# A change to a kernel

A Trainium2 kernel in raw Bass. Each change is traced through the code before it is run; then its result is given, and at the end why.

## The inputs

From the reference program:

~~~python
kernel_name = 'mk_cond_resid_d1_seqx_r2_324d77'
_drawn_inputs = setup_inputs
def setup_inputs(seed: int=0):
    np.random.seed(seed)
    _w = jnp.asarray
    def _rec_inputs():
        import jax
        import jax.numpy as jnp
        _rk = jax.random.key(seed)
        x = 7.22e-05 + 1 * jax.random.normal(jax.random.fold_in(_rk, 1), (16, 512, 1024), jnp.float32)
        _lenS = 512 - jax.random.randint(jax.random.fold_in(_rk, 7), (16,), 0, max(1, 512 // 4) + 1, jnp.int32)
        _lenS2 = 512 - jax.random.randint(jax.random.fold_in(_rk, 8), (16,), 0, max(1, 512 // 4) + 1, jnp.int32)
        cond_2048 = jax.random.bernoulli(jax.random.fold_in(_rk, 11), 0.5063, (16, 1024)).astype(jnp.float32)
        return (x, cond_2048)
    x, cond_2048 = _rec_inputs()
    def _L0_cond_setup():
        import jax, jax.numpy as jnp
        import numpy as np
        NH = 8
        NEG = -1e+30
        key = jax.random.key(seed)
        k1, k2, k3, k4 = jax.random.split(key, 4)
        B, D, T = (4, 512, 1024)
        x = jax.random.normal(k1, (B, D, T), dtype=jnp.float32)
        mask = jax.random.randint(k2, (B, T), 0, 2).astype(jnp.float32)
        lim = float(np.sqrt(6.0 / (D + D)))
        Wq = jax.random.uniform(k3, (D, D), dtype=jnp.float32, minval=-lim, maxval=lim)
        Wo = jax.random.uniform(k4, (D, D), dtype=jnp.float32, minval=-lim, maxval=lim)
        return {'x': x, 'mask': mask, 'Wq': Wq, 'Wo': Wo}
    _L0_cond_all = _L0_cond_setup()
    _L0_cond_in = {k: v for k, v in _L0_cond_all.items() if k in ('Wq', 'Wo')}
    del _L0_cond_all
    return {'x': x, 'cond_2048': cond_2048, 'L0_cond_Wq': _L0_cond_in['Wq'], 'L0_cond_Wo': _L0_cond_in['Wo']}
def setup_inputs(seed=0):
    import zlib
    import numpy as np
    out = dict(_drawn_inputs(seed))
    spreads = {}
    factors = {}
    for name, (base, spread) in spreads.items():
        noise = np.random.default_rng([zlib.crc32(name.encode()), seed]).standard_normal(out[name].shape)
        drawn = base * np.exp(spread * noise) if base else spread * noise
        out[name] = jnp.asarray(drawn.astype(out[name].dtype))
    for name, factor in factors.items():
        out[name] = (out[name] * factor).astype(out[name].dtype)
    return out
~~~

## The kernel

This version passes the check below. Parts that the changes do not touch are left out, as marked.

~~~python
from contextlib import ExitStack
import concourse.bass as bass
from concourse import mybir
P = 128
F32 = mybir.dt.float32
F32R = mybir.dt.float32r
BF16 = mybir.dt.bfloat16
F16 = mybir.dt.float16
I32 = mybir.dt.int32
ALU = mybir.AluOpType
ACT = mybir.ActivationFunctionType
AX = mybir.AxisListType
HEADS = 8
DK = 64
PAIRS = HEADS // 2
NEG = -1e30
SLOTS = 4
# ... lines 18 to 50 left out
STEPS_540 = [
    (0, ((0, 0, 270, 0), (1, 0, 242, 270))),
    (1, ((0, 270, 540, 0), (2, 0, 242, 270))),
    (None, ((4, 324, 540, 0),)),
    (2, ((1, 242, 540, 0), (3, 0, 176, 298))),
    (3, ((2, 242, 540, 0), (3, 176, 352, 298))),
# ... lines 57 to 84 stand in the diff
    (2, 0): [("gather", 0, 5), ("gather", 0, 6), ("scatter", -1, 0)], (2, 4): [("gather", 0, 7), ("gather", 0, 8)],
    (3, 0): [("gather", 0, 9), ("sum_tokens", 0, 5)], (3, 2): [("scatter", -1, 1)], (3, 4): [("scatter", -1, 2), ("sum_tokens", 0, 6)],
    (4, 0): [("sum_tokens", 0, 7), ("gather", 2, 0)], (4, 2): [("scatter", -1, 3)], (4, 4): [("sum_tokens", 0, 8), ("gather", 2, 1)],
# ... lines 88 to 90 left out
class Form:
    def __init__(self, name, NT, R, T, NP, NA, split, steps=()):
        self.name, self.NT, self.R, self.T = name, NT, R, T
# ... lines 94 to 103 left out
        self.in_place = bool(steps)
        self.SU = len(steps) if steps else 2 * NT
        pieces = [piece for _, group in steps for piece in group]
        self.spare_red = sum(len(steps[j][1]) for j in REDUCE_ORDER[:REDUCE_ORDER.index(SPARE) + 1]) if steps else 0
        self.max_ends = [max((i + 1 for i, piece in enumerate(piece for j in REDUCE_ORDER for piece in steps[j][1]) if piece[0] == k),
                             default=0) for k in range(NT)] if steps else []
        self.EU = len(pieces) if steps else 2 * NT
# ... lines 111 to 114 left out
    def rows(self, k):
        return self.RL if k == self.NTALL - 1 else self.R
def in_place_jobs(has_prev, has_next):
# ... lines 118 to 124 stand in the diff
            if has_prev or chunks is None or len(chunks) == 4:
                table[h, slot].append((0, name, arg, chunks))
# ... lines 127 to 138 stand in the diff
    return table
def misc_jobs(form, has_prev, has_next):
    NT = form.NT
    if form.in_place:
        return in_place_jobs(has_prev, has_next)
    table = {(h, k): [] for h in range(HEADS) for k in range(NT)}
    def whole(part, name, arg, at):
        table[at].append((part, name, arg, None))
    def in_chunks(name, arg, first, last):
        if first == last:
            table[first] += [(0, name, arg, (0, 1)), (1, name, arg, (2, 3))]
        else:
            table[first] += [(0, name, arg, (0,)), (1, name, arg, (1,))]
            table[last] += [(0, name, arg, (2,)), (1, name, arg, (3,))]
    if form.split:
        for h in range(HEADS):
            if h > 0 or has_prev:
                whole(1, "L", h - 1, (h, 2))
        for pair, places in V_STEPS.items():
            if pair < PAIRS or has_next:
                for i, (h, k, part) in enumerate(places):
                    whole(part, "V", (pair, i), (h, k))
        for first, last, name, arg in PAIR_STEPS:
            if (has_prev if name == "out" else name == "w" or arg[0] < PAIRS or has_next):
                in_chunks(name, arg, *(LAST_W_AT if name == "w" and not has_next else (first, last)))
# ... lines 164 to 173 left out
        for jobs in table.values():
# ... lines 175 to 195 left out
    for jobs in table.values():
        jobs.sort(key=lambda entry: entry[0])
    return table
def pool_jobs(form, has_prev, has_next, has_third):
    NT, NTAIL = form.NT, form.NTAIL
    table = {(h, k): [] for h in range(HEADS) for k in range(NT)}
    steps = list(table)
    if form.in_place:
        for at, jobs in IN_PLACE_POOL.items():
# ... lines 205 to 248 left out
def masked_at(form):
    return MASKED_AT if form.split else [(2, 4)]
def vector_jobs(form, has_prev, has_next):
    table = {(h, k, a): [] for h in range(HEADS) for k in range(form.NT) for a in range(2)}
    for h in range(HEADS):
        if h > 0 or has_prev:
            for quarter, at in enumerate(RECIPROCAL_AT if form.split else [(2, 1), (3, 0), (3, 1), (4, 0)]):
                table[(h, *at)].append(("reciprocal", quarter))
            for half, at in enumerate(SCALE_AT if form.split else [(4, 1), (4, 1)]):
                table[(h, *at)].append(("scale", half))
    if form.split:
        for at, pair in CTX_LOW_AT.items():
            if pair < PAIRS - 1 or has_prev:
                table[at].append(("ctx_low", pair))
        if not has_next:
            for k, at in enumerate(LAST_W_PART_AT):
                table[at].append(("w_part", k))
    return table
def front_jobs(form):
    if form.in_place:
        return ([("xT", k, -1) for k in range(form.NT)] + [("proj", (0, 0), 0), ("proj", (0, 1), 0)]
                + [("V", (0, 0), 0), ("V", (0, 1), 0), ("proj", (1, 0), 0), ("order", 1, 0), ("proj", (1, 1), 0)]
                + [("first", 0, 0)] + [("mT", (0, part), 0) for part in range(len(ROW_PARTS))])
    return ([("xT", k, -1) for k in range(form.NT)] + [("proj", (0, 0), 0), ("proj", (0, 1), 0)]
            + [("V", (0, 0), 0), ("V", (0, 1), 0), ("proj", (1, 0), 0)]
# ... lines 274 to 288 stand in the diff
        out = []
        for name, arg, back in jobs:
# ... lines 291 to 297 stand in the diff
    def give_table(table, ended):
        out, banks = {}, {}
        for step, jobs in table.items():
            out[step] = []
            for part, name, arg, chunks in jobs:
                before = None
                ends = chunks is None or chunks[-1] == 3
                if bankless(name):
# ... lines 306 to 312 stand in the diff
                    del banks[name, arg]
                out[step].append((part, name, arg, chunks, bank, before, ends))
        assert not banks
        return out, ended
    def one_later(ended):
        return [(bank, job and (job[0], job[1], job[2] - 1)) for bank, job in ended]
    front, ended = give_list(front_jobs(form), [(0, None), (1, None)])
    tables = []
    for b in range(batches):
        table, ended = give_table(misc_jobs(form, b > 0, b < batches - 1), ended if b == 0 else one_later(ended))
# ... lines 323 to 330 stand in the diff
def wait_alone(eng, sem, value, passed):
    if not isinstance(value, int) or value > 0:
        eng.wait_ge(sem, value)
        eng.sem_inc(passed, 1)
def attention_kernel(nc, x_rows, mask_t, wq, wqT, woT, out_rows, B, T, D):
    KD = D // P
# ... lines 337 to 339 left out
    SCALE = float(DK) ** -0.5
    with ExitStack() as ctx:
# ... lines 342 to 347 left out
        ST = [psum(f"scores{i}", [P, 512], F32) for i in range(3)]
        MX = [psum(f"max_scores{i}", [P, 512], F32) for i in range(2)]
# ... lines 350 to 365 left out
        wqT_loaded, loaded, mask_loaded, consts_made, iotas_made, consts_cast, mask_cast, counted, pos_step, pos_done, g_made, \
            g_kept, place_step, onehots_made, perm_made, idx_made, jidx_made, ops_cleared = sems.values()
# ... lines 368 to 371 left out
        exp_done, xT_kept, hi_done, v_kept = sem("exp_done"), sem("xT_kept"), sem("hi_done"), sem("v_kept")
# ... lines 373 to 377 left out
        ctx_done, xv_done, xsum_step, masks_made = sem("ctx_done"), sem("xv_done"), sem("xsum_step"), sem("masks_made")
# ... lines 379 to 499 left out
        def _(sp):
# ... lines 501 to 503 left out
            def body(f, t, plan):
                NT, R = f.NT, f.R
                def copy_operands(s, h):
                    slot, r0, stage = h % SLOTS, DK * (h % 2), (h // 2) % 2
# ... lines 508 to 536 left out
        def _(pool):
# ... lines 538 to 549 left out
            def body(f, t, plan):
# ... lines 551 to 580 left out
                def job(name, ahead, arg, b):
# ... lines 582 to 606 left out
                def add_tile(s, h, k):
# ... lines 608 to 614 left out
                    pool.wait_ge(exp_done, f.EU * s + f.tile_ends[k])
# ... lines 616 to 625 left out
                def batch(b, par, table, has_prev, has_next):
                    jobs = pool_jobs(f, has_prev, has_next, b + 2 < B)
# ... lines 628 to 653 left out
        def _(act):
            act.wait_ge(consts_made, 8)
            def body(f, t, plan):
# ... lines 657 to 681 left out
                def job(name, arg, bank, b, par):
# ... lines 683 to 711 left out
                    elif name == "V":
# ... lines 713 to 717 left out
                        nc.scalar.copy(t["V"][:R, g % 2, 4 * part:4 * part + n, :],
                                       MB[bank][:R, 0:n * P].rearrange("r (k c) -> r k c", k=n)).then_inc(v_kept, 1)
                def keep_sums(s, bank):
                    act.wait_ge(l_ready, s + 1)
                    at_least(act, ctx_done, s)
                    if f.in_place:
                        nc.scalar.activation(t["rsum"][:], MB[bank][:, 0:H], ACT.Ln, bias=tiny[:, 0:1]).then_inc(logs_done, 1)
                        act.wait_ge(logs_done, s + 1)
                        nc.scalar.activation(t["rsum"][:], t["rsum"][:], ACT.Exp, scale=-1.0).then_inc(rsum_done, 1)
                        return
                    nc.scalar.activation(t["rsum"][:], MB[bank][:, 0:H], ACT.Identity,
                                         bias=tiny[:, 0:1]).then_inc(rsum_done, 1)
                def row_part(h, part, s, bank):
                    act.wait_ge(mT_ready, 2 * s + part + 1)
                    at_least(act, s_ready, f.SU * (s - SLOTS + 1))
                    first, past = ROW_PARTS[part]
                    nc.scalar.copy(t["ops"][DK:DK + 1, h % SLOTS, OPX, R * first:R * past],
                                   MB[bank][0:1, 0:R * (past - first)]).then_inc(mrow_done, 1)
# ... lines 736 to 744 left out
                def ctx_high(b, pair):
                    act.wait_ge(ctx_done, HEADS * b + 2 * pair + 2)
# ... lines 747 to 765 left out
                for name, arg, bank, before in plan[0]:
# ... lines 767 to 770 left out
                    elif name not in ("order", "first"):
                        job(name, arg, bank, 0 if name in ("proj", "V") else -1, 1)
                    if f.split and (name, arg) == ("xT", NT - 1):
                        keep_G(1, MX[1])
                    if f.in_place and (name, arg) == ("V", (0, 0)):
                        keep_G(2, ST[1])
                    if f.in_place and (name, arg) == ("proj", (1, 0)):
                        keep_G(3, ST[2])
                if f.split and not f.in_place:
# ... lines 780 to 783 left out
                def exponentials(s, h, b, j, scores):
                    pieces = f.steps[j][1]
                    act.wait_ge(s_ready, f.SU * s + SCORE_ORDER.index(j) + 1)
                    for i, (k, q0, q1, c0) in enumerate(pieces):
# ... lines 788 to 791 left out
                        nc.scalar.activation(t["Pt"][:R, n % f.NP, q0:q1],
                                             scores[:R, c0:c0 + q1 - q0], ACT.Exp,
                                             bias=t["kbias"][:R, b, k:k + 1], scale=SCALE).then_inc(exp_done, 1)
                def batch_in_place(b, par, table, has_prev, has_next):
                    def finish(h, slot):
# ... lines 797 to 822 stand in the diff
                                elif has_prev:
# ... lines 824 to 832 stand in the diff
                        return
                    for h in range(HEADS):
                        s = HEADS * b + h
                        for k in range(NT):
# ... lines 837 to 844 left out
                            for half in range(2):
                                act.wait_ge(s_ready, 2 * n + half + 1)
                                nc.scalar.activation(t["Pt"][:R, (NT * s + k) % f.NP, half * H:half * H + H],
                                                     ST[(2 * (NT * h + k) + half) % 3][:R, 0:H], ACT.Exp,
                                                     bias=t["kbias"][:R, b, k:k + 1],
                                                     scale=SCALE).then_inc(exp_done, 1)
                            for part, name, arg, chunks, bank, before, ends in table[h, k]:
                                if not ends:
                                    continue
                                if name == "L":
                                    keep_sums(s - 1, bank)
                                elif name == "mT":
                                    max_row(arg, b, s + 1, bank)
                                elif name != "order":
                                    job(name, arg, bank, b, par)
                            if f.split and not has_prev and (h, k) in WO_HIGH_AT:
                                wo_high(WO_HIGH_AT.index((h, k)))
                            if f.split and (h, k) in CTX_HIGH_AT:
                                pair = CTX_HIGH_AT[h, k]
                                if pair < PAIRS - 1:
# ... lines 865 to 867 left out
                            if has_next and (h, k) in masked_at(f):
                                zero_masked(b + 1, masked_at(f).index((h, k)))
# ... lines 870 to 877 stand in the diff
            fitting_form(act, body)
        @block.vector
        def _(dve):
# ... lines 881 to 903 left out
            def body(f, t, plan):
# ... lines 905 to 986 left out
                def column_part(s, h, part):
                    first, past = ROW_PARTS[part]
                    dve.wait_ge(mx_red, f.EU * s + max(f.max_ends[first:past]))
# ... lines 990 to 994 left out
                def job(name, arg, bank, b, par, s):
# ... lines 996 to 1000 left out
                        nc.vector.tensor_tensor(t["L"][:, g % 2, cols], MB[bank][:, 0:H],
                                                t["H"][:, g % 2, cols].bitcast(F32), ALU.subtract).then_inc(lo_done, 1)
# ... lines 1003 to 1012 left out
                def reciprocal(s, quarter):
                    dve.wait_ge(rsum_done, s + 1)
                    cols = slice(H * quarter // 4, H * (quarter + 1) // 4)
                    nc.vector.reciprocal(t["rsum"][:, cols], t["rsum"][:, cols]).then_inc(recip_step, 1)
                def correct(s, bank):
                    dve.wait_ge(rsum_done, s + 1)
                    nc.vector.tensor_tensor(t["rtmp"][:], t["rsum"][:], MB[bank][:, 0:H], ALU.mult).then_inc(recip_step, 1)
                def normalize(s):
                    dve.wait_ge(recip_step, 2 * s + 1)
                    nc.vector.scalar_tensor_tensor(out=t["rsum"][:], in0=t["rtmp"][:], scalar=-2.0, in1=t["rsum"][:], op0=ALU.add,
                                                   op1=ALU.mult).then_inc(recip_step, 1)
                def ctx_low(b, pair):
                    dve.wait_ge(ctx_hi_done, PAIRS * b + pair + 1)
                    nc.vector.tensor_tensor(t["ctxT_lo"][:, pair, :], t["ctx"][:, pair % 2, :],
                                            t["ctxT"][:, pair, :].bitcast(F32), ALU.subtract).then_inc(ctx_lo_done, 1)
                def scale(s, h, b, par, half):
                    if half == 0:
                        dve.wait_ge(recip_step, (2 if f.in_place else 4) * (s + 1))
# ... lines 1031 to 1041 left out
                    if f.in_place:
# ... lines 1043 to 1045 left out
                        if half == 1:
                            last.then_inc(ctx_done, 1)
# ... lines 1048 to 1051 left out
                    if half == 1:
                        last.then_inc(ctx_done, 1)
                def alone(name, arg, b, par, h):
                    if name == "reciprocal":
                        reciprocal(HEADS * b + h, arg)
                    elif name == "scale":
                        if h < 0:
                            scale(HEADS * b + h, HEADS + h, b - 1, 1 - par, arg)
                        else:
                            scale(HEADS * b + h, h, b, par, arg)
                    elif name == "ctx_low":
                        ctx_low(b - 1 if arg == PAIRS - 1 else b, arg)
                    elif name == "w_part":
                        add_w_part(b, arg)
# ... lines 1066 to 1100 left out
                if f.in_place:
                    nc.vector.memset(t["mxp"][:, :, NT - 1, 2:3], -3e38).then_inc(pad_set, 1)
# ... lines 1103 to 1116 stand in the diff
                    if f.split and (name, arg) == ("xT", NT - 1):
                        move_tables()
                    if f.split and (name, arg) == ("proj", (0, 0)):
                        hot_tiles(t["late_hot_tile"])
                    if f.split and (name, arg) == ("proj", (0, 1)):
                        hot_row_of(1)
                if not f.in_place:
                    for m in range(2 * NT):
                        reduce_max(1, 1, m)
                def batch_in_place(b, par, table, has_prev, has_next):
                    def finish(h, slot, names):
# ... lines 1128 to 1134 stand in the diff
                        for j, step in enumerate(REDUCE_ORDER):
                            slot = SCORE_ORDER.index(step) + 1
                            if step != SPARE:
# ... lines 1138 to 1170 stand in the diff
                        return
                    extras = vector_jobs(f, has_prev, has_next)
                    late = []
                    for h in range(HEADS):
                        s = HEADS * b + h
                        for k in range(NT):
                            for a in range(2):
                                if h < HEADS - 2 or has_next:
                                    reduce_max(s + 2, h + 2, 2 * k + a)
                                done = [j for j in table[h, k] if j[1] in ("proj", "out", "xT", "order") and j[6]]
                                due = [j for j in done if j[0] == 0] if a == 1 else late
                                for part, name, arg, chunks, bank, before, ends in due:
                                    job(name, arg, bank, b, par, s - 1)
                                if a == 1:
                                    late = [j for j in done if j[0] == 1]
                                for name, arg in extras[h, k, a]:
                                    alone(name, arg, b, par, h - 1)
                                if f.split and not has_prev and a == 0 and (h, k) in HOT_ROW_AT:
                                    hot_row_of(2 + HOT_ROW_AT.index((h, k)))
                    assert not late
                def tail(jobs):
# ... lines 1192 to 1199 stand in the diff
                                alone("ctx_low", PAIRS - 1, B, B % 2, -1)
                    if f.split:
                        for k, bank in enumerate(MX + ST):
                            finish_last(k, bank)
                run_batches(dve, f, plan, batch, tail)
            fitting_form(dve, body)
        @block.tensor
        def _(pe):
# ... lines 1208 to 1216 left out
            def body(f, t, plan):
                NT, R, C, H, NTALL = f.NT, f.R, f.C, f.H, f.NTALL
                def order(b, bank, col):
# ... lines 1220 to 1263 left out
                def scores(s, s2, h, k):
# ... lines 1265 to 1268 left out
                    banks, count = [], 2 * NT * HEADS
# ... lines 1270 to 1279 left out
                def first_product(s, s4, h, j):
# ... lines 1281 to 1284 left out
                    at_least(pe, exp_done, f.EU * (s - 1) + f.step_ends[j])
# ... lines 1286 to 1300 left out
                def spare_piece(h, mb, both):
# ... lines 1302 to 1304 left out
                                            start=True, stop=not both)
                    if both:
# ... lines 1307 to 1317 stand in the diff
                                                    t["Pt"][:R, (NT * s + k) % f.NP, half_cols(half)],
                                                    start=(k == 0), stop=(k == NT - 1))
                        last.then_inc(pv_done, 1)
                def times_values(s, p, h, k):
                    if k == 0:
                        at_least(pe, ctx_done if f.split else ct_kept, s)
                        at_least(pe, v_kept, 2 * p + 2)
                        if f.split:
                            at_least(pe, mrow_done, min(s + 3, HEADS * B))
                    for half in range(2):
                        pe.wait_ge(exp_done, 2 * (NT * s + k) + half + 1)
                        last = nc.tensor.matmul(CT[DK * half:DK * half + DK, 0:H],
                                                t["V"][:R, (h // 2) % 2, k, DK * (h % 2):DK * (h % 2) + DK],
# ... lines 1331 to 1333 left out
                def bank_left(name, arg, b):
                    if name == "xT":
                        at_least(pe, xlo_done if f.split else xT_kept, NT * (b + 1) + arg + 1)
                    elif name == "xbar":
# ... lines 1338 to 1340 left out
                    elif name == "first":
# ... lines 1342 to 1370 left out
                def job(name, arg, bank, before, b, par, s, chunks=range(KD)):
# ... lines 1372 to 1398 left out
                    elif name == "proj":
                        g, half = arg
                        if chunks[0] == 0:
                            pe.wait_ge(xlo_done if f.split else xT_kept, NT * (b + g // PAIRS + 1))
# ... lines 1403 to 1407 left out
                    elif name == "V":
                        g, part = arg
                        pe.wait_ge(q_kept if f.keeps_q else lo_done, 2 * (PAIRS * b + g) + 2)
# ... lines 1411 to 1418 left out
                            last = nc.tensor.matmul(mb[:R, P * i:P * i + P], t["L"][:, g % 2, cols], identR[:],
                                                    start=False, stop=True)
                        last.then_inc(v_ready, 1)
                    elif name == "mT" and f.in_place:
                        first, past = ROW_PARTS[arg[1]]
# ... lines 1424 to 1428 left out
                    elif name == "mT":
                        pe.wait_ge(mcol_done, s + 1)
                        if f.split:
                            at_least(pe, ctx_done, s - 2)
# ... lines 1433 to 1435 left out
                    elif name == "L":
# ... lines 1437 to 1441 left out
                    elif name == "out":
                        if chunks[0] == 0:
                            pe.wait_ge(ctx_lo_done if f.split else ctx_done, (PAIRS if f.split else HEADS) * b)
# ... lines 1445 to 1452 left out
                for (name, arg, bank, before), (_, _, b) in zip(plan[0], front_jobs(f)):
                    if before:
                        bank_left(*before)
# ... lines 1456 to 1462 stand in the diff
                            pe.wait_ge(g_kept, 2)
                        for m in range(2 * NT):
# ... lines 1465 to 1471 stand in the diff
                        make_G(1, MX[1], (arg,))
                    if f.in_place and name in ("proj", "V") and arg[0] == 0:
                        make_G(2 + (name == "V"), ST[1 + (name == "V")], (2 * arg[1], 2 * arg[1] + 1))
                if not f.in_place:
# ... lines 1476 to 1483 left out
                def misc(jobs, b, par, s, part):
                    for at, name, arg, chunks, bank, before, ends in jobs:
                        if at == part and not (name == "L" and f.split):
                            job(name, arg, bank, before, b, par, s + 1 if name == "mT" else s - 1, chunks or range(KD))
                def batch_in_place(b, par, table, has_prev, has_next):
                    def run(h, slot):
                        for part, name, arg, chunks, bank, before, ends in table[h, slot]:
                            job(name, arg, bank, before, b, par, HEADS * b + (arg if name == "L" else arg[0] if name == "mT" else h),
                                chunks or range(KD))
                    for h in range(HEADS):
# ... lines 1494 to 1497 left out
                                first_product(s + 1, 2 * b + (h + 1) // SLOTS, h + 1, j)
                        for j in SCORE_ORDER[:5]:
# ... lines 1500 to 1510 stand in the diff
                        return
                    for h in range(HEADS):
                        s = HEADS * b + h
                        for k in range(NT):
# ... lines 1515 to 1521 left out
                            for at, name, arg, chunks, bank, before, ends in table[h, k]:
                                if name == "L" and f.split:
                                    job(name, arg, bank, before, b, par, s - 1)
                            for back, tile in f.values_at.get(k, ()):
                                if h >= back:
                                    times_values(s - back, PAIRS * b + (h - back) // 2, h - back, tile)
                                elif has_prev:
                                    times_values(s - 1, PAIRS * b - 1, HEADS - 1, tile)
                            misc(table[h, k], b, par, s, 1)
                def out_of_pairs(k, bank, pairs):
                    if pairs[0] == 0:
                        pe.wait_ge(ctx_lo_done, PAIRS * B - 1)
                        if bank in MX and not f.in_place:
                            pe.wait_ge(mx_red, 2 * NT * HEADS * B)
                        else:
                            pe.wait_ge(exp_done, f.EU * HEADS * B)
                    else:
                        pe.wait_ge(ctx_lo_done, PAIRS * B)
# ... lines 1540 to 1544 left out
                def tail(jobs):
                    def last_values():
                        for tiles in f.values_at.values():
                            for back, tile in tiles:
                                if back:
                                    times_values(HEADS * B - 1, PAIRS * B - 1, HEADS - 1, tile)
                    if not f.split:
                        last_values()
                        for name, arg, bank, before in jobs:
                            job(name, arg, bank, before, B, B % 2, HEADS * B - 1)
                        return
                    banks = MX + ST
# ... lines 1557 to 1563 stand in the diff
                    for k in range(NT):
                        if k > 2:
                            out_of_pairs(k, banks[k], range(3))
                        out_of_pairs(k, banks[k], range(3, 4))
                run_batches(pe, f, plan, batch, tail)
# ... lines 1569 to 1574 left out
    B, D, T = x.shape
# ... lines 1576 to 1590 left out
~~~

## The check

Each version is built for the chip and then run in the instruction-level simulator with its race detector on. The run must end, and the outputs must be finite and agree with the reference within bounds. A version can fail by a data race, a semaphore race, a deadlock, NaN or inf, wrong values, a read of memory that it has not written, or a refusal by the build. The simulator fills memory that was never written with NaN and refuses most reads of bytes that still belong to an earlier tile.

## Change 1, to the kernel above

~~~diff
--- before.py
+++ after.py
@@ -57,28 +57,29 @@
     (4, ((3, 352, 540, 324), (4, 0, 324, 0)))]
 SPARE = 2
 EXP_AND_LN = 6
-REDUCE_ORDER = (0, 1, 3, 2, 4, 5)
+REDUCE_ORDER = (0, 1, 2, 3, 4, 5)
 SCORE_ORDER = (0, 1, 3, 4, 5, 2)
 ROW_PARTS = ((0, 3), (3, 5))
 COLUMN_AFTER = {4: 0, 5: 1}
 IN_PLACE_JOBS = {
-    0: [(1, "proj", (1, 1), (0, 1)), (2, "proj", (1, 1), (2, 3)), (3, "proj", (2, 0), (0, 1)), (4, "proj", (2, 0), (2, 3)),
-        (5, "proj", (2, 1), (0, 1)), (6, "proj", (2, 1), (2, 3))],
-    1: [(1, "out", 0, (0,)), (2, "out", 0, (1,)), (3, "out", 0, (2,)), (4, "out", 0, (3,)), (5, "V", (1, 0), None),
-        (5, "proj", (3, 0), (0, 1)), (6, "V", (1, 1), None), (6, "proj", (3, 0), (2, 3))],
-    2: [(1, "out", 1, (0,)), (2, "out", 1, (1,)), (3, "out", 1, (2,)), (4, "out", 1, (3,)), (5, "out", 2, (0, 1)),
-        (6, "out", 2, (2, 3))],
-    3: [(1, "out", 3, (0,)), (2, "out", 3, (1,)), (3, "out", 3, (2,)), (4, "out", 3, (3,)), (5, "V", (2, 0), None),
-        (5, "proj", (3, 1), (0, 1)), (6, "V", (2, 1), None), (6, "proj", (3, 1), (2, 3))],
-    4: [(1, "out", 4, (0,)), (2, "out", 4, (1,)), (3, "out", 4, (2,)), (4, "out", 4, (3,)), (5, "xT", 0, None), (6, "xT", 1, None)],
-    5: [(1, "xT", 2, None), (2, "xT", 3, None), (3, "xT", 4, None), (4, "V", (3, 0), None), (5, "proj", (4, 0), (0, 1)),
-        (6, "V", (3, 1), None), (6, "proj", (4, 0), (2, 3))],
-    6: [(1, "proj", (4, 1), (0, 1)), (2, "proj", (4, 1), (2, 3)), (3, "proj", (5, 0), (0, 1)), (4, "proj", (5, 0), (2, 3)),
-        (5, "xbar", 0, None), (5, "V", (4, 0), None), (6, "V", (4, 1), None)],
-    7: [(1, "w", 0, (0,)), (2, "w", 0, (1,)), (3, "w", 0, (2,)), (4, "w", 0, (3,))]}
+    0: [(2, "V", (0, 0), None), (4, "V", (0, 1), None), (4, "proj", (1, 1), (0,)), (5, "proj", (1, 1), (1, 2)),
+        (6, "proj", (1, 1), (3,)), (6, "proj", (2, 0), (0,)), (7, "proj", (2, 0), (1, 2)), (8, "proj", (2, 0), (3,))],
+    1: [(2, "V", (1, 0), None), (4, "V", (1, 1), None), (4, "proj", (2, 1), (0,)), (5, "proj", (2, 1), (1, 2)),
+        (6, "proj", (2, 1), (3,)), (6, "out", 0, (0,)), (7, "out", 0, (1, 2)), (8, "out", 0, (3,))],
+    2: [(2, "out", 1, (0,)), (4, "out", 1, (1,)), (5, "out", 1, (2,)), (6, "out", 1, (3,)), (6, "out", 2, (0,)),
+        (7, "out", 2, (1, 2)), (8, "out", 2, (3,))],
+    3: [(2, "V", (2, 0), None), (4, "V", (2, 1), None), (4, "proj", (3, 0), (0,)), (5, "proj", (3, 0), (1, 2)),
+        (6, "proj", (3, 0), (3,)), (6, "out", 3, (0,)), (7, "out", 3, (1, 2)), (8, "out", 3, (3,))],
+    4: [(2, "proj", (3, 1), (0, 1)), (4, "proj", (3, 1), (2,)), (5, "proj", (3, 1), (3,)), (5, "out", 4, (0,)),
+        (6, "out", 4, (1,)), (7, "out", 4, (2,)), (8, "out", 4, (3,))],
+    5: [(2, "xT", 0, None), (4, "xT", 1, None), (5, "xT", 2, None), (6, "V", (3, 0), None), (6, "xT", 3, None),
+        (7, "V", (3, 1), None), (7, "xT", 4, None), (8, "xbar", 0, None)],
+    6: [(2, "proj", (4, 0), (0, 1)), (4, "proj", (4, 0), (2, 3)), (5, "proj", (4, 1), (0, 1)), (6, "proj", (4, 1), (2, 3)),
+        (7, "proj", (5, 0), (0, 1)), (8, "proj", (5, 0), (2, 3))],
+    7: [(2, "w", 0, (0,)), (4, "w", 0, (1,)), (5, "w", 0, (2,)), (6, "w", 0, (3,))]}
 IN_PLACE_ORDER_AT = [(1, 2), (1, 3), (1, 4), (1, 5), (1, 6), (2, 2), (2, 3), (2, 4), (2, 5), (3, 2), (3, 3), (3, 4), (3, 6), (4, 2)]
 IN_PLACE_HOT_ROW_AT = [(0, 0), (0, 2), (1, 2), (1, 3), (1, 4), (1, 5), (2, 0), (2, 2), (2, 3), (2, 4), (2, 5), (3, 2), (3, 3), (3, 4)]
-IN_PLACE_CTX_HIGH_AT = {0: 3, 4: 0, 5: 1, 6: 2}
+IN_PLACE_CTX_HIGH_AT = {1: 3, 5: 0, 6: 1, 7: 2}
 IN_PLACE_POOL = {
     (0, 0): [("add_w", -1, 0), ("add_w", -1, 1)], (0, 2): [("scatter", -1, 5)], (0, 4): [("add_w", -1, 2), ("scatter", -1, 6)],
     (1, 0): [("add_w", -1, 3), ("scatter", -1, 7)], (1, 2): [("add_w", -1, 4)], (1, 4): [("scatter", -1, 8), ("scatter", -1, 9)],
@@ -118,7 +119,7 @@
     table = {(h, slot): [] for h in range(HEADS) for slot in range(1, 9)}
     for h, jobs in IN_PLACE_JOBS.items():
         for slot, name, arg, chunks in jobs:
-            if name == "out" and not has_prev or name == "xT" and not has_next or arg == (1, 1) and not has_prev and name == "proj":
+            if name == "out" and not has_prev or name == "xT" and not has_next or not has_prev and (name, arg) in (("proj", (1, 1)), ("V", (0, 0)), ("V", (0, 1))):
                 continue
             if name in ("proj", "V") and arg[0] >= PAIRS and not has_next:
                 continue
@@ -127,12 +128,13 @@
             elif chunks[-1] == 3:
                 table[h, slot].append((0, name, arg, None))
         if h < HEADS - 1 or has_next:
-            table[h, 4].insert(0, (0, "first", h + 1, None))
+            table[h, 3].insert(0, (0, "first", h + 1, None))
         table[h, 2].insert(0, (0, "second", h, None))
         if h < HEADS - 1 or has_next:
-            table[h, 7].append((0, "mT", (h + 1, 0), None))
-            table[h, 8].append((0, "mT", (h + 1, 1), None))
-        table[h, 8].append((0, "L", h, None))
+            table[h, 7].insert(0, (0, "mT", (h + 1, 0), None))
+            table[h, 8].insert(0, (0, "mT", (h + 1, 1), None))
+        if h > 0 or has_prev:
+            table[h, 4].insert(0, (0, "L", h - 1, None))
     if not has_prev:
         for i, at in enumerate(IN_PLACE_ORDER_AT):
             table[at].append((0, "order", 2 + i, None))
@@ -274,15 +276,15 @@
             + ([("order", 1, 0)] if form.split else []) + [("proj", (1, 1), 0)]
             + [("proj", (2, 0), 0), ("mT", 0, 0)])
 def tail_jobs(form):
-    if form.in_place:
-        return []
     return [("L", -1, 0)] + ([] if form.split else [("out", k, 0) for k in range(form.NT)])
 def with_banks(form, batches):
     def bankless(name):
         return form.split and not form.in_place and name == "mT"
-    def give(name, arg, back, ended, busy):
-        bank = next(k for k, job in ended if k not in busy)
-        return bank, dict(ended)[bank]
+    def give(ended, busy, soon):
+        order = [k for k, job in ended if k not in busy]
+        jobs = dict(ended)
+        bank = order[-1] if soon and jobs[order[0]] and jobs[order[0]][0] == "L" else order[0]
+        return bank, jobs[bank]
     def end(bank, job, ended):
         return [entry for entry in ended if entry[0] != bank] + [(bank, job)]
     def give_list(jobs, ended):
@@ -291,7 +293,7 @@
             if bankless(name):
                 out.append((name, arg, None, None))
                 continue
-            bank, before = give(name, arg, back, ended, ())
+            bank, before = give(ended, (), False)
             ended = end(bank, (name, arg, back), ended)
             out.append((name, arg, bank, before))
         return out, ended
@@ -306,7 +308,7 @@
                     out[step].append((part, name, arg, chunks, None, None, True))
                     continue
                 if chunks is None or chunks[0] == 0:
-                    banks[name, arg], before = give(name, arg, 0, ended, banks.values())
+                    banks[name, arg], before = give(ended, banks.values(), form.in_place and step[1] in (4, 5))
                 bank = banks[name, arg]
                 if ends:
                     ended = end(bank, (name, arg, 0), ended)
@@ -323,8 +325,6 @@
         tables.append(table)
     tail, _ = give_list(tail_jobs(form), one_later(ended))
     return front, tables, tail
-def sums_bank_of(table, h=HEADS - 1):
-    return next(entry[4] for entry in table[h, 8] if entry[1] == "L")
 def at_least(eng, sem, value):
     if not isinstance(value, int) or value > 0:
         eng.wait_ge(sem, value)
@@ -797,26 +797,25 @@
                         for part, name, arg, chunks, bank, before, ends in table[h, slot]:
                             if not ends:
                                 continue
-                            if name == "mT":
+                            if name == "L":
+                                keep_sums(HEADS * b + arg, bank)
+                            elif name == "mT":
                                 row_part(arg[0], arg[1], HEADS * b + arg[0], bank)
-                            elif name not in ("L", "order", "first", "second"):
+                            elif name not in ("order", "first", "second"):
                                 job(name, arg, bank, b, par)
-                    sums_bank = sums_bank_of(plan[1][b - 1])
                     for h in range(HEADS):
                         s = HEADS * b + h
                         for j in range(len(f.steps)):
                             if j == SPARE:
                                 bank = next(entry[4] for entry in table[h, 2] if entry[1] == "second")
                             exponentials(s, h, b, j, MB[bank] if j == SPARE else S[f.steps[j][0]])
-                            if j == 0 and (h > 0 or has_prev):
-                                keep_sums(s - 1, sums_bank)
                             if j != SPARE:
                                 finish(h, SCORE_ORDER.index(j) + 1)
                             if j == 3 and has_next and 2 <= h < 2 + f.NA:
                                 zero_masked(b + 1, h - 2)
                             if not has_prev and h in (0, 1) and j in (1, 4):
                                 wo_high(2 * h + (j == 4))
-                            if j == 4 and h in IN_PLACE_CTX_HIGH_AT:
+                            if j == 1 and h in IN_PLACE_CTX_HIGH_AT:
                                 pair = IN_PLACE_CTX_HIGH_AT[h]
                                 if pair < PAIRS - 1:
                                     ctx_high(b, pair)
@@ -824,9 +823,6 @@
                                     ctx_high(b - 1, pair)
                         for slot in (6, 7, 8):
                             finish(h, slot)
-                        sums_bank = sums_bank_of(table, h)
-                    if not has_next:
-                        keep_sums(HEADS * B - 1, sums_bank)
                 def batch(b, par, table, has_prev, has_next):
                     if f.in_place:
                         batch_in_place(b, par, table, has_prev, has_next)
@@ -870,8 +866,7 @@
                 def tail(jobs):
                     if not f.split:
                         keep_ctx(HEADS * B - 1, HEADS - 1)
-                    if not f.in_place:
-                        keep_sums(HEADS * B - 1, jobs[0][2])
+                    keep_sums(HEADS * B - 1, jobs[0][2])
                     if f.split:
                         ctx_high(B - 1, PAIRS - 1)
                 run_batches(act, f, plan, batch, tail)
@@ -1103,14 +1098,14 @@
                 for name, arg, bank, before in plan[0]:
                     if name == "mT" and f.in_place:
                         if arg[1] == 0:
-                            for j in REDUCE_ORDER[4:]:
+                            for j in REDUCE_ORDER[3:]:
                                 reduce_step(0, 0, j, S[f.steps[j][0]])
                         column_part(0, 0, arg[1])
                     elif name == "mT":
                         for m in range(2 * NT):
                             reduce_max(0, 0, m)
                     elif name == "first":
-                        for j in REDUCE_ORDER[:3]:
+                        for j in REDUCE_ORDER[:2]:
                             reduce_step(0, 0, j, S[f.steps[j][0]])
                         reduce_step(0, 0, SPARE, MB[bank])
                     job(name, arg, bank, -1 if name == "xT" else 0, 1 if name == "xT" else 0, 0)
@@ -1128,7 +1123,6 @@
                         for part, name, arg, chunks, bank, before, ends in table[h, slot]:
                             if ends and name in names:
                                 job(name, arg, bank, b, par, 0)
-                    sums_bank = sums_bank_of(plan[1][b - 1])
                     for h in range(HEADS):
                         s = HEADS * b + h
                         ahead = h < HEADS - 1 or has_next
@@ -1138,33 +1132,29 @@
                                 finish(h, slot, ("out",))
                             if ahead:
                                 if step == SPARE:
-                                    bank = next(entry[4] for entry in table[h, 4] if entry[1] == "first")
+                                    bank = next(entry[4] for entry in table[h, 3] if entry[1] == "first")
                                 reduce_step(s + 1, h + 1, step, MB[bank] if step == SPARE else S[f.steps[step][0]])
                                 if step in COLUMN_AFTER:
                                     column_part(s + 1, h + 1, COLUMN_AFTER[step])
                             if step != SPARE:
                                 finish(h, slot, ("proj", "xT", "order"))
-                            if j == 0 and (h > 0 or has_prev):
-                                correct(s - 1, sums_bank)
+                            if j == 4 and (h > 0 or has_prev):
+                                correct(s - 1, next(entry[4] for entry in table[h, 4] if entry[1] == "L"))
+                            if j == 5 and (h > 0 or has_prev):
                                 normalize(s - 1)
                                 for half in range(2):
                                     alone("scale", half, b, par, h - 1)
                             if not has_prev and (h, j) in IN_PLACE_HOT_ROW_AT:
                                 hot_row_of(2 + IN_PLACE_HOT_ROW_AT.index((h, j)))
-                            if h in IN_PLACE_CTX_HIGH_AT and j == 5:
+                            if h in IN_PLACE_CTX_HIGH_AT and j == 2:
                                 pair = IN_PLACE_CTX_HIGH_AT[h]
                                 if pair < PAIRS - 1 or has_prev:
                                     alone("ctx_low", pair, b, par, h)
-                        finish(h, 6, ("proj", "out", "xT", "order"))
-                        sums_bank = sums_bank_of(table, h)
+                        for slot in (6, 7, 8):
+                            finish(h, slot, ("proj", "out", "xT", "order"))
                     if not has_next:
                         for k in range(NT):
                             alone("w_part", k, b, par, 0)
-                        correct(HEADS * B - 1, sums_bank)
-                        normalize(HEADS * B - 1)
-                        for half in range(2):
-                            alone("scale", half, B, B % 2, -1)
-                        alone("ctx_low", PAIRS - 1, B, B % 2, -1)
                 def batch(b, par, table, has_prev, has_next):
                     if f.in_place:
                         batch_in_place(b, par, table, has_prev, has_next)
@@ -1192,8 +1182,12 @@
                     for name, arg, bank, before in jobs:
                         job(name, arg, bank, B, B % 2, HEADS * B - 1)
                         if name == "L":
-                            for quarter in range(4):
-                                alone("reciprocal", quarter, B, B % 2, -1)
+                            if f.in_place:
+                                correct(HEADS * B - 1, bank)
+                                normalize(HEADS * B - 1)
+                            else:
+                                for quarter in range(4):
+                                    alone("reciprocal", quarter, B, B % 2, -1)
                             for half in range(2):
                                 alone("scale", half, B, B % 2, -1)
                             if f.split:
@@ -1307,11 +1301,13 @@
                         last = nc.tensor.matmul(mb[:R, c0:c0 + q1 - q0], ops[:, OPY, tile_cols(k)], ops[:, OPX, q0:q1],
                                                 start=False, stop=True)
                     last.then_inc(s_ready if both else mx_ready, 1)
-                def all_values(s, p, h):
-                    pe.wait_ge(v_kept, 2 * p + 2)
-                    at_least(pe, ctx_done, s)
-                    pe.wait_ge(exp_done, f.EU * (s + 1))
-                    for k in range(NT):
+                def values(s, tiles):
+                    h, p = s % HEADS, s // 2
+                    for k in tiles:
+                        if k == 0:
+                            pe.wait_ge(v_kept, 2 * p + 2)
+                            at_least(pe, ctx_done, s)
+                            pe.wait_ge(exp_done, f.EU * (s + 1))
                         for half in range(2):
                             last = nc.tensor.matmul(CT[DK * half:DK * half + DK, 0:H],
                                                     t["V"][:R, (h // 2) % 2, k, DK * (h % 2):DK * (h % 2) + DK],
@@ -1456,7 +1452,7 @@
                     if f.split and (name, arg) == ("proj", (0, 0)):
                         pe.wait_ge(wlo_done, 1)
                     if name == "mT" and f.in_place and arg[1] == 0:
-                        for j in REDUCE_ORDER[4:]:
+                        for j in REDUCE_ORDER[3:]:
                             first_product(0, 0, 0, j)
                     elif name == "mT" and not f.in_place:
                         if f.split:
@@ -1465,7 +1461,7 @@
                             max_scores(0, 0, 0, m)
                     if name == "first":
                         pe.wait_ge(g_kept, KD)
-                        for j in REDUCE_ORDER[:3]:
+                        for j in REDUCE_ORDER[:2]:
                             first_product(0, 0, 0, j)
                     job(name, arg, bank, None, b, b % 2, 0)
                     if f.split and name == "xT" and arg < KD:
@@ -1500,11 +1496,11 @@
                             second_product(s, h, j)
                         for slot, j in enumerate(SCORE_ORDER[:5], 1):
                             run(h, slot)
+                            if (h > 0 or has_prev) and slot <= 3:
+                                values(s - 1, ((0, 1), (2,), (3, 4))[slot - 1])
                             next_head(j)
-                        run(h, 6)
-                        run(h, 7)
-                        all_values(s, PAIRS * b + h // 2, h)
-                        run(h, 8)
+                        for slot in (6, 7, 8):
+                            run(h, slot)
                 def batch(b, par, table, has_prev, has_next):
                     if f.in_place:
                         batch_in_place(b, par, table, has_prev, has_next)
@@ -1557,7 +1553,9 @@
                     out_of_pairs(0, banks[0], range(3))
                     for name, arg, bank, before in jobs:
                         job(name, arg, bank, before, B, B % 2, HEADS * B - 1)
-                    if not f.in_place:
+                    if f.in_place:
+                        values(HEADS * B - 1, range(NT))
+                    else:
                         last_values()
                     for k in (1, 2):
                         out_of_pairs(k, banks[k], range(3))
~~~

### Trace

1. The hunks in order.
   - `REDUCE_ORDER` becomes (0,1,2,3,4,5). `IN_PLACE_JOBS` is rewritten, and V(0,·) of a batch moves into head 0. `IN_PLACE_CTX_HIGH_AT` becomes {1:3,5:0,6:1,7:2}.
   - `in_place_jobs`: skips V(0,·) when `not has_prev`, moves "first" to slot 3, puts "mT" at the head of slots 7 and 8, and moves "L" to slot 4 with arg h-1.
   - `tail_jobs` now returns an L. `give` gains `soon`. `sums_bank_of` goes.
   - ACT: `keep_sums` is driven by the table at slot 4, `ctx_high` runs at j == 1, and the tail keeps the last sums.
   - DVE: the front uses [3:] and [:2]. `correct` is at j == 4, `normalize` and `scale` at j == 5, `ctx_low` at j == 2. Slots 7 and 8 are finished too, and the last head goes to `tail`.
   - PE: `all_values` becomes `values(s - 1, ...)` in slots 1 to 3. The front follows the new order, and the tail does L and then values.

2. Order of first products against reductions. PE runs `run(h, slot)` and then `next_head(j)` over 0,1,3,4,5, with "first" (step 2) in slot 3. The issue order is 0,1,2,3,4,5, which is the new `REDUCE_ORDER`. The front issues [:2], "first", [3:] on both PE and DVE. `spare_red` becomes 2+2+1 = 5. Tiles 0 to 2 end with step 4, a count of 9 both before and after, so `COLUMN_AFTER` {4:0,5:1} still follows the pieces it waits for. Consistent.

3. Misc banks (two, from `[(0, None), (1, None)]`). Middle head 2: slot 2 gives bank a to "second" and b to out 1, which is held. Slot 3 gives a to "first", and slot 4 gives a to L. In slot 6 out 1 ends on b and out 2 takes a. In slots 7 and 8 mT takes b. Head 0: slot 2 has second a, V b; slot 3 first a; slot 4 L b, V(0,1) a. The `proj` then sees L as oldest and `soon` picks order[-1] = a. Head 4: proj(3,1) is held while L takes the other bank; in slot 5 out 4 takes proj's. Never are both banks held when a third is asked for, so `order[0]` exists.

4. Can PE wait on an L bank for ever? In slot 6 it may wait for `correct(s-1)`, which DVE reaches at j == 4. DVE there needs the first products through step 4, issued by PE slot 4, and `rsum_done`. ACT gives that in finish(h,4), after exponentials 0 to 4. Those need `s_ready`, from second products issued at the head's start and in slot 2. `keep_sums` needs `ctx_done` s-1, from the scale at j == 5 of the previous head. There is no cycle.

5. CT and ctx. `values(s-1)` waits `at_least(pe, ctx_done, s)` with the argument s-1, so head s-2 has been scaled. That scale runs at DVE j == 5 of the previous head, which needs only that head's slot 5. `pv_done` for s-1 is complete after slot 3. `normalize` waits `recip_step` 2(s-1)+1, and `scale` waits 2s. The counts advance by two a head: correct, then normalize. Closed.

6. Pairs in `ctx[pair % 2]`. Pair 0 must be read before head 4's scale, at (5, j=5). `ctx_high` is at (5, j=1) and `ctx_low` at (5, j=2), earlier in the same DVE order. Pair 1 is read in head 6 and overwritten at (7, j=5). Pair 2 is read in head 7 and overwritten at (1, j=5) of the next batch. Pair 3 is read in head 1 and overwritten in head 3. Waits: pair 2 in head 7 needs `ctx_done` 8b+6, which is met in head 6; pair 3 needs 8b, met in head 0. Out 4 ends at (4,8), before `ctx_high(b,0)` in head 5. Out 0 starts at (1,6), after `ctx_low` of pair 3.

7. V's two slots. V(0) is written in head 0 over pair 2, used last in head 6. V(1) in head 1 goes over the previous pair 3, whose head 7 is consumed in head 0 slots 1 to 3. V(2) in head 3 is over pair 0, whose head 1 is consumed in head 2. V(3) in head 5 is over pair 1, consumed in head 4. The first uses are in heads 1, 3, 5 and 7, guarded by `v_kept` 2p+2. Head 1 of a batch uses V(0), kept by head 0 slot 4. Good.

8. L/H and `q` stages. V(g) must read stage g%2 of `q` before proj(g+2) overwrites it. V(0,1) is at (0,4) and proj(2,0) ends at (0,8). V(1) at (1,4), proj(3,0) ends at (3,6). V(2) at (3,4), proj(4,0) at (6,4). V(3) at (5,7), proj(5,0) at (6,8). Operands: head 2 needs proj(1,1), done at (0,6), used from (1,1). Head 6 needs proj(3,1), done at (4,5), used at (5,1). The next head 0 needs proj(4,1), done at (6,6), used at (7,1). In batch 0, V(0,·) and proj(1,1) come from the front and are skipped. xT in head 5 follows the last proj of this batch.

9. Pt lifetime. Is a tile of s-1 overwritten by an exponential of s before `values(s-1)` and the pool sums have read it? Tiles are at `n % f.NP`. `NP` is in lines left out, and so is ACT's wait (788 to 791). In a middle batch, "first" in slot 3 takes the bank of "second", so it waits for the step 2 exponential (tile 4), and tiles 3 and 4 of `values` come after it. An NP of 5 or 6 would close a cycle there; tile 4 with NP of 7 needs tile 2, issued in slot 2, and any larger value is easier. `pv_done` rises per tile (its line stands inside the k loop), which suits a ring longer than one head. The printed lines neither show NP nor a fault.

10. Batch edges. In batch 0, head 0, no L is in slot 4, and DVE's `next(...)` is guarded by `h > 0 or has_prev`, the condition of the table. In batch b > 0, L has arg -1, giving s = 8b-1 on PE and in `keep_sums(HEADS * b + arg)`. In batch B-1, head 7, L(6) is on one bank while w is held on the other from slot 2 to 6. The tail L then takes L(6)'s bank, released by `correct`.

11. Tail. PE: `out_of_pairs(0, ...)` waits `ctx_lo_done` 4B-1. `ctx_low` of pair 2 runs at (7, j=2), so this is met. Then come L and `values(HEADS * B - 1, range(NT))`. ACT `keep_sums` needs `l_ready` and `ctx_done` 8B-1, from (7, j=5). DVE does correct, normalize, scale and `ctx_low` of pair 3, and ACT's `ctx_high` waits `ctx_done` 8B. PE's wait for 4B follows. `correct` reads the bank in `jobs`, the same one PE wrote. No engine waits on its own later work.

12. Slots 6 to 8 on DVE. Jobs now end in slots 7 and 8 (out, proj, xT). The loop `for slot in (6, 7, 8)` finishes them all; ACT's loop already did. Slots 1 to 5 are finished at their steps, and slot 6 is not finished twice, as SPARE is excluded. `mT` at slot 7 follows `column_part` after step 4, and at slot 8 the one after step 5. No evacuation is lost.

13. Weighing. No printed line gives a fault. The riskiest new access is `values(s - 1)` reading Pt and writing CT while head s is under way. CT is closed by `at_least(pe, ctx_done, s)` and V by `v_kept`; Pt rests on an unseen ring length, the main remaining risk, and that would show as a deadlock. The forecast is a pass.

Verdict before the run: it passes the check (chance of passing: 72 in 100).

### Result

The version deadlocked.

~~~text
DeadlockException: Deadlock detected!
simulate(): machine quiescent with 8 timeline(s) still parked — deadlock:
  Core 0: PE waits for DVE, DVE waits for PE.
  The program has branches, so an instruction said to be still to come may never run.
  Core 0: PE is stuck at I-60117 (EventSemaphore, just before kernel.py:1364): lo_done (Sem143) is 15 and must be >= 16. DVE I-41425 (TensorTensor, kernel.py:996) would add 1, but comes 4 instructions after I-41418, where DVE is stuck; 368 more instructions would add to it.
  Core 0: DVE is stuck at I-41418 (TensorReduce, kernel.py:980): mx_ready (Sem119) is 83 and must be >= 84. PE I-60123 (Matmult, kernel.py:1281) would add 1, but comes 5 instructions after I-60117, where PE is stuck; 4012 more instructions would add to it.
  Core 0: ACT is stuck at I-16666 (EventSemaphore, just before kernel.py:734): mT_ready (Sem126) is 26 and must be >= 27. PE I-60131 (Matmult, kernel.py:1422) would add 1, but comes 12 instructions after I-60117, where PE is stuck; 485 more instructions would add to it.
  Core 0: SP is stuck at I-202 (EventSemaphore, just before kernel.py:514): lo_done (Sem143) is 15 and must be >= 16. DVE I-41425 (TensorTensor, kernel.py:996) would add 1, but comes 4 instructions after I-41418, where DVE is stuck; 368 more instructions would add to it.
  Core 0: PL is stuck at I-5056 (TensorTensor, kernel.py:616): exp_done (Sem129) is 143 and must be >= 149. ACT I-16674 (Activation, kernel.py:792) would add 1, but comes 5 instructions after I-16666
~~~

## Trying a fix

PE waits for `lo_done` 16: `proj` raises it twice a pair, so 16 is `proj (3, 1)` of batch 1. DVE waits for `mx_ready` 84: six steps a head, so step 5 of head 13, issued by `next_head(5)` in batch 1, head 4, after `run(4, 5)`. There the new table ends `proj (3, 1)` and starts `out 4`. With L oldest, the slot 5 `soon` rule gives `out 4` the bank just ended. Its evacuation stands in `finish(h, 5, ...)`, behind `reduce_step` of step 5, which PE issues only after `out 4`: a cycle. Trace step 3 names the bank choice without this consequence. The `out 4` entry at slot 5 is the fault. It must start after step 5's product; slot 6 then takes L's bank, as heads 1 to 3 do. The other slot 5 starts reuse banks of jobs ended in slot 4 or earlier.

~~~diff
--- before.py
+++ after.py
@@ -71,6 +71,6 @@
     3: [(2, "V", (2, 0), None), (4, "V", (2, 1), None), (4, "proj", (3, 0), (0,)), (5, "proj", (3, 0), (1, 2)),
         (6, "proj", (3, 0), (3,)), (6, "out", 3, (0,)), (7, "out", 3, (1, 2)), (8, "out", 3, (3,))],
-    4: [(2, "proj", (3, 1), (0, 1)), (4, "proj", (3, 1), (2,)), (5, "proj", (3, 1), (3,)), (5, "out", 4, (0,)),
-        (6, "out", 4, (1,)), (7, "out", 4, (2,)), (8, "out", 4, (3,))],
+    4: [(2, "proj", (3, 1), (0, 1)), (4, "proj", (3, 1), (2,)), (5, "proj", (3, 1), (3,)),
+        (6, "out", 4, (0, 1)), (7, "out", 4, (2,)), (8, "out", 4, (3,))],
     5: [(2, "xT", 0, None), (4, "xT", 1, None), (5, "xT", 2, None), (6, "V", (3, 0), None), (6, "xT", 3, None),
         (7, "V", (3, 1), None), (7, "xT", 4, None), (8, "xbar", 0, None)],
~~~

With `out 4` in slot 6, step 5's first product precedes any bank wait, so DVE can pass its reduction. L's bank is released by `correct` at j == 4, a wait that slot 6 of heads 1 to 3 already passed. The chunks still run 0 to 3 and end in slot 8, so no count changes. Batch 0 already ran the bank pattern of head 5. What remains is a fault later in batch 1 or in the rewritten tail, which the deadlock would have hidden. Chance of passing: 77 in 100.

The patched version passed the check.

The run confirms that starting `out 4` in slot 6 removes the deadlock, and that the rest of the change meets the check in the simulator; the patched version was not run on a chip. It cures the fault. Given up is the chunk of `out 4` in slot 5. The forecast's "any bank wait" holds only for `out 4`: `first` and L may wait earlier. The slot 5 `soon` rule stays, so `step[1] in (4, 5)` is another place to mend: with slot 5 taken out of it, `out 4` would take L's bank, which `correct` frees before DVE's reduction of step 5. The try's "must start after step 5's product" therefore holds only while `out 4` reuses the bank of proj(3,1).

## Why change 1 failed

The deciding rule is in the code: each engine meets its waits in program order, so a bank must be freed by work that stands before anything its next user holds back. Before the change, `give` took the bank whose job had ended longest ago, and `out 4` began in slot 1 of head 4, where no proj ended; proj(3,1) had ended in slot 6 of head 3. Batch 0 has no out jobs, so it gets through.

The PSUM page of the Trainium skill calls the VectorE queue strict FIFO and says MATMULs start and complete in program order, so a chip would hang too (not run).

The trace in hindsight. Step 3 reached the fault and passed over it: "in slot 5 out 4 takes proj's". It checked only that a bank is free for assignment, and assumed its previous job would be evacuated in time. What mattered was where DVE finishes slot 5 relative to the first product that PE issues after `run`.

Step 4 then asked only about L's banks and concluded "There is no cycle"; the bank handed back by proj(3,1) was not tested. Step 12 checked that every job is finished, not when. Step 13's worry about the ring length of Pt was not the failure, and its claim that no printed line gives a fault is false. Step 2's 9 counts all pieces through step 4; `max_ends` of tiles 0 to 2 gives 8, before and after, so its conclusion stands.

To carry over. When a change alters how shared PSUM banks are picked, take each job with its bank's previous job, first of all where one ends and the other starts in the same slot, and check that the evacuating engine frees the bank before it waits for anything the writer issues from that job on.
